# A change to a kernel

A Trainium2 kernel in raw Bass. Each change is traced through the code before it is run; then its result is given, and at the end why.

## The inputs

From the reference program:

~~~python
kernel_name = 'mk_early_fusion_d1_tok_img1024_r4_c33859'
~~~

The reference program's inputs, by name, type and shape:

~~~text
x: float32 [8, 64, 256, 4]
txt: float32 [8, 128, 256]
L0_tok_Wq_w: float32 [64, 64]
L0_tok_Wq_b: float32 [64]
L0_tok_Wk_w: float32 [64, 64]
L0_tok_Wk_b: float32 [64]
L0_tok_Wv_w: float32 [64, 64]
L0_tok_Wv_b: float32 [64]
L0_tok_w_bias: float32 [256, 256]
L0_tok_out_w: float32 [256, 256]
L0_tok_out_b: float32 [256]
L0_tok_ln_g: float32 [256]
L0_tok_ln_b: float32 [256]
L0_tok_local_mask: bool [256, 256]
L0_attn_W_in: float32 [256, 1024]
L0_attn_conv_w: float32 [512, 4]
L0_attn_conv_b: float32 [512]
L0_attn_W_x: float32 [512, 48]
L0_attn_W_dt: float32 [16, 512]
L0_attn_b_dt: float32 [512]
L0_attn_A_log: float32 [512, 16]
L0_attn_D: float32 [512]
L0_attn_W_out: float32 [512, 256]
L0_attn_gamma: float32 [256]
L0_attn_beta: float32 [256]
L0_ffn_norm_w: float32 [256]
L0_ffn_w_macro: float32 [4, 256]
L0_ffn_w_micro: float32 [4, 2, 256]
L0_ffn_w1: float32 [8, 512, 256]
L0_ffn_w2: float32 [8, 256, 512]
~~~

## The kernel

This version passes the check below. Parts that the changes do not touch are left out, as marked.

~~~python
from contextlib import ExitStack
import concourse.bass as bass
from concourse import mybir
F32 = mybir.dt.float32
BF16 = mybir.dt.bfloat16
F16 = mybir.dt.float16
I32 = mybir.dt.int32
ACT = mybir.ActivationFunctionType
ALU = mybir.AluOpType
AX = mybir.AxisListType.X
P = 128
B, F, L, H = 8, 64, 256, 4
LT = 128
D = H * F
T = L + LT
TB = T // P
LB = L // P
KB = D // P
DIN = 2 * D
M = DIN // P
S = 16
R = D // 16
TAPS = 4
G, EPG = 4, 2
E = G * EPG
FF = 512
FB = FF // P
LOOPS = 2
NX = LOOPS * E
LOG = G + E
W_TOP = 2.0 ** 14
LN_EPS, RMS_EPS, TOP_EPS = 1e-5, 1e-6, 1e-9
# ... lines 33 to 69 stand in the diff
        def sb(name, shape, dt=F32):
            return ctx.enter_context(nc.sbuf_tensor(name, shape, dt))
        def pb(name, shape):
            return ctx.enter_context(nc.psum_tensor(name, shape, F32))
        sems = {}
        def sem(name):
            sems[name] = ctx.enter_context(nc.semaphore(name))
            return sems[name]
        W1 = sb("W1", [P, 2, E, KB, FF], F16)
        W2 = sb("W2", [P, E, FB, D])
        WIN = sb("WIN", [P, KB, 2 * DIN])
        WX = sb("WX", [P, M, P])
        WDT = sb("WDT", [R, DIN])
        WOUT = sb("WOUT", [P, M, D])
        OW = sb("OW", [P, KB, D])
        WQ = sb("WQ", [F + 1, 4 * F])
        EWT = sb("EWT", [P, LB, L])
        ROW = sb("ROW", [P, len(ROWS), D])
        CHAN = sb("CHAN", [P, M, CH])
# ... lines 89 to 93 left out
        WSCALE = sb("WSCALE", [P, KB])
# ... lines 95 to 100 left out
        X = sb("X", [F + 1, H, L])
        YTT = sb("YTT", [P, KB, L])
        H1 = sb("H1", [P, TB, D])
        X2 = sb("X2", [P, TB, D])
        X2T = sb("X2T", [P, KB, T])
        STAT = sb("STAT", [P, TB, 6])
        MV = sb("MV", [P, TB, 2])
        VE = sb("VE", [P, TB])
        RSTD = sb("RSTD", [P, TB])
        U = sb("U", [P, M, T])
        SZ = sb("SZ", [P, M, T])
        DT = sb("DT", [R, T])
        BC3 = sb("BC3", [P, T], BF16)
        DEL = sb("DEL", [P, M, T])
        DU = sb("DU", [P, M, T])
        Y = sb("Y", [P, M, T])
        DA = sb("DA", [P, 2, M, T])
        DB = sb("DB", [P, M, T])
        HS = sb("HS", [P, M, T])
        HC = sb("HC", [P, 2, M, T])
        XB, EX, CONV = DB, HS, HS
        OPE, LNO = HC[:, 0], HC[:, 1]
        scratch = HC[:, :, :, :].rearrange("p a m t -> p (a m t)")
        EK = scratch[:, 0:1024].rearrange("p (b n) -> p b n", b=LB)
        SG = scratch[:, 1024:1536].rearrange("p (b n) -> p b n", b=LB)
        RES = scratch[:, 1536:2048].rearrange("p (b n) -> p b n", b=LB)
# ... lines 127 to 132 left out
        Z = sb("Z", [P, TB, D])
        ZN = sb("ZN", [P, TB, D])
        OUT = scratch[:, 0:TB * D].rearrange("p (b n) -> p b n", b=TB)
        ZNT = sb("ZNT", [P, LOOPS, 2, KB, T], F16)
        HH = sb("HH", [P, 2, FB, T])
        STAGE = HH[:, :, :, :].rearrange("p a f t -> p (a f t)").rearrange("p (s k n) -> p s k n", s=3, k=KB)
        SS = sb("SS", [P, TB])
        SSE = sb("SSE", [P, TB])
# ... lines 141 to 147 left out
        TOP = sb("TOP", [P, 6, TB, G])
        TS = sb("TS", [P, 2, TB])
        YS = sb("YS", [P, TB, D])
        COMB = sb("COMB", [P, LOOPS, TB, E])
        HP = pb("HP", [P, 2, 512])
        YP = pb("YP", [P, 2, 512])
# ... lines 154 to 162 stand in the diff
        prepared = ctx.enter_context(nc.semaphore("prepared"))
        prep_chain = ctx.enter_context(nc.semaphore("prep_chain"))
        arrived = ctx.enter_context(nc.semaphore("arrived"))
# ... lines 166 to 171 stand in the diff
        proj_done = sem("proj_done")
        q_exped = sem("q_exped")
        k_exped = sem("k_exped")
        kv_made = sem("kv_made")
        res_made = sem("res_made")
# ... lines 177 to 184 left out
        var4, rstd4 = sem("var4"), sem("rstd4")
        h1_scaled = sem("h1_scaled")
        h1_made = sem("h1_made")
        x2_made = sem("x2_made")
# ... lines 189 to 194 stand in the diff
        dbc_done = sem("dbc_done")
        dt_copied = sem("dt_copied")
        bc_split = sem("bc_split")
        delta_done = sem("delta_done")
        xb_made = sem("xb_made")
# ... lines 200 to 208 left out
        hc_made = sem("hc_made")
        y_summed = sem("y_summed")
# ... lines 211 to 217 stand in the diff
        zn_turned = [sem(f"zn_turned{j}") for j in range(LOOPS)]
        znt_high = [sem(f"znt_high{j}") for j in range(LOOPS)]
        znt_low = [sem(f"znt_low{j}") for j in range(LOOPS)]
        logits_done = [sem(f"logits_done{j}") for j in range(LOOPS)]
# ... lines 222 to 233 stand in the diff
        y_scaled = sem("y_scaled")
        y_added = sem("y_added")
        out_made = sem("out_made")
        stored = sem("stored")
        first, last = min(s.num for s in sems.values()), max(s.num for s in sems.values())
# ... lines 239 to 251 left out
        def _(sp):
            loads = [(WQ[:, :], w_qkv), (EWT[:, :, :], w_bias_t), (OW[:, :, :], out_w),
                     (ROW[:, :, :], rows), (IDENT[:, :], ident), (WIN[:, :, :], w_in),
                     (CHAN[:, :, :], chan), (WX[:, :, :], w_x), (WDT[:, :], w_dt), (WOUT[:, :, :], w_out),
# ... lines 256 to 282 stand in the diff
                            oi = out[i - 1].rearrange("(b p) d -> p b d", p=P)
                        else:
                            oi = out[bass.ds(i - 1, 1), :, :].rearrange("a (b p) d -> p (a b) d", p=P)
                        eng.dma_start(oi, OUT[:, :, :]).then_inc(stored, 16)
                        eng.wait_ge(stored, 16)
            def meet_sp(eng, i):
                turn = i + 1 if isinstance(i, int) else eng.snap(i + 1)
                eng.sem_inc(arrived, 1)
                eng.wait_ge(go, turn)
                eng.sem_inc(sp_seen, 1)
            run(sp, emit, meet_sp)
# ... lines 294 to 324 stand in the diff
                        pe.wait_ge(q_exped, LB)
                        for tb in range(LB):
                            for s in range(LB):
                                mm = mix_matmul(MP[:, tb, :], EWT[:, s, tb * P:(tb + 1) * P], EK[:, s, :], s, LB)
                            mm.then_inc(mixed, 1)
# ... lines 330 to 336 left out
                    elif stage == "mix_out":
# ... lines 338 to 342 left out
                        mm.then_inc(out_projected, 1)
                    elif stage == "turn_x2":
                        pe.wait_ge(x2_made, 1)
                        for kb in range(KB):
                            for tb in range(TB):
# ... lines 348 to 379 stand in the diff
                        mix_matmul(MP[:, k % 2, 0:T], PICK[:, k:k + 1].to_broadcast([P, P]), BC3[:, :], 0, 1)
                        if k >= 2:
                            pe.wait_ge(hc_made, k - 1)
                        mix_matmul(MP[:, 2 + k % 2, 0:T], PICK[:, S + k:S + k + 1].to_broadcast([P, P]), BC3[:, :], 0, 1)\
                            .then_inc(bc_cast, 1)
                    elif stage == "mamba_out":
                        pe.wait_ge(y_gated, 1)
                        for tb in range(TB):
                            for m in range(M):
                                mm = mix_matmul(MP[:, tb // 2, (tb % 2) * D:(tb % 2 + 1) * D],
                                                Y[:, m, tb * P:(tb + 1) * P], WOUT[:, m, :], m, M)
# ... lines 391 to 403 stand in the diff
                                for j, (a, b) in enumerate(((0, 0), (0, 1), (1, 0))):
                                    mm = mix_matmul(LGP[k][:, tb * LOG:(tb + 1) * LOG],
                                                    ZNT[:, k, a, kb, tb * P:(tb + 1) * P],
# ... lines 407 to 426 stand in the diff
            act.wait_ge(weights_in, 16 * 14)
            act.wait_ge(prep_chain, 1)
            nc.scalar.activation(EWT[:, :, :], EWT[:, :, :], ACT.Exp).then_inc(prepared, 1)
            nc.scalar.activation(CHAN[:, :, C_A:], CHAN[:, :, C_A:], ACT.Exp).then_inc(prep_chain, 1)
            act.wait_ge(prep_chain, 2)
# ... lines 432 to 446 stand in the diff
                                             ACT.Copy).then_inc(ytt_copied, 1)
# ... lines 448 to 461 stand in the diff
                    elif stage == "delta":
# ... lines 463 to 474 stand in the diff
                        if k == 0:
                            act.wait_ge(del_made, 1)
                        if k >= 2:
                            act.wait_ge(scanned, k - 1)
                        for m in range(M):
                            ins = nc.scalar.activation(DA[:, k % 2, m, 1:], DEL[:, m, 1:], ACT.Exp,
# ... lines 481 to 513 stand in the diff
                        act.wait_ge(w1_in[(E + k) % 3], 16 * ((E + k) // 3 + 1))
                        for kb in range(KB):
                            nc.scalar.activation(W1[:, 0, k, kb, :], STAGE[:, (E + k) % 3, kb, :], ACT.Copy,
                                                 scale=WSCALE[:, kb:kb + 1]).then_inc(w1_high, 1)
# ... lines 518 to 524 left out
        def _(dve):
# ... lines 526 to 537 left out
            def emit(dve, i, mamba, experts):
                count = [0]
                def link(ins):
                    count[0] += 1
                    ins.then_inc(v_chain, 1)
                    dve.wait_ge(v_chain, count[0])
# ... lines 544 to 557 left out
                def normalise(dst, src, blocks, rstd):
                    dve.wait_ge(rstd, 1)
                    for tb in range(blocks):
                        ins = v.tensor_scalar(dst[:, tb, :], src[:, tb, :], MV[:, tb, 0:1], RSTD[:, tb:tb + 1],
                                              ALU.subtract, ALU.mult)
                        if tb < blocks - 1:
# ... lines 564 to 572 stand in the diff
                def wide(ap):
# ... lines 574 to 589 stand in the diff
                        link(v.scalar_tensor_tensor(out=DD[:, :, :], in0=SG[:, :, :], scalar=1.0,
                                                    in1=MP[:, 0:LB, D:], op0=ALU.add, op1=ALU.mult))
                        link(v.reciprocal(DD[:, :, :], DD[:, :, :]))
                        v.tensor_tensor(YT[:, :, :], DD[:, :, :], MP[:, 0:LB, 0:D], ALU.mult).then_inc(yt_made, 1)
                    elif stage == "mix_out":
                        dve.wait_ge(out_projected, 1)
# ... lines 596 to 621 stand in the diff
                            a, b = 32 * q, 32 * q + 32
                            src = MP[a:b, 2, 0:T]
# ... lines 624 to 646 left out
                    elif stage == "scan":
# ... lines 648 to 657 left out
                        v.tensor_tensor_scan(wide(HS[:, :, :]), wide(DA[:, k % 2]), wide(DB[:, :, :]), 0.0,
                                             ALU.mult, ALU.add).then_inc(scanned, 1)
                        dve.wait_ge(scanned, k + 1)
                        if k >= 2:
                            dve.wait_ge(y_summed, k - 1)
                        v.tensor_tensor(HC[:, k % 2], HS[:, :, :],
# ... lines 664 to 670 stand in the diff
                                             MP[:, 0, :].rearrange("p (b n) -> p b n", b=2), ALU.add))
                        link(v.tensor_tensor(X2[:, 2, :], X2[:, 2, :], MP[:, 1, 0:D], ALU.add))
                        variance(X2, var3)
                        link(normalise(X2, X2, TB, rstd3))
                        link(v.tensor_tensor(X2[:, :, :], X2[:, :, :],
                                             ROW[:, 3:4, :].to_broadcast([P, TB, D]), ALU.mult))
                        link(v.tensor_tensor(X2[:, :, :], X2[:, :, :],
# ... lines 678 to 683 stand in the diff
                    elif stage == "w1_max":
                        dve.wait_ge(w1_in[k % 3], 16 * (k // 3 + 1))
                        v.tensor_reduce(WMAX[:, k, :], STAGE[:, k % 3], AX, ALU.max, apply_absolute_value=True).then_inc(w1_maxed, 1)
                    elif stage == "w1_scale":
# ... lines 688 to 700 left out
                        v.tensor_tensor(WRF[:, :, :], WRF[:, :, :], WSCALE[:, :].unsqueeze(2).to_broadcast([P, KB, LOG]),
                                        ALU.mult).then_inc(w1_scaled, 1)
                        dve.wait_ge(w1_scaled, 1)
# ... lines 704 to 711 stand in the diff
                                            ALU.mult).then_inc(zn_made[k], 1)
                        dve.wait_ge(znt_high[k], 1)
                        v.tensor_tensor(ZNT[:, k, 1], ZTP[k][:, :, 0:T], ZNT[:, k, 0], ALU.subtract)\
                            .then_inc(znt_low[k], 1)
                    elif stage == "weigh":
# ... lines 717 to 757 left out
                        link(v.tensor_tensor(weight, lead, kept, ALU.mult))
                        link(v.tensor_tensor(second, micro[:, :, :, 1], micro[:, :, :, 0], ALU.is_gt))
# ... lines 760 to 767 stand in the diff
                    elif stage == "handover":
                        if experts:
# ... lines 770 to 773 left out
        def _(pool):
            pool.wait_ge(prepared, 3)
            def emit(pool, i, mamba, experts):
# ... lines 777 to 780 left out
                for stage, k in schedule(mamba, experts):
# ... lines 782 to 790 left out
                    elif stage == "states_in":
                        pool.wait_ge(u_made, M)
                        for m in range(M):
# ... lines 794 to 800 stand in the diff
                        g.tensor_tensor(Y[:, :, :], Y[:, :, :], HC[:, k % 2], ALU.add).then_inc(y_summed, 1)
# ... lines 802 to 812 stand in the diff
                    elif stage == "w1_scale":
# ... lines 814 to 827 stand in the diff
                pool.sem_clear(range(first, last + 1))
                pool.sem_clear(arrived)
# ... lines 830 to 834 left out
def kernel(**inputs):
# ... lines 836 to 857 left out
        pick[32 * q + np.arange(32), np.arange(32)] = 1.0
    lower = np.tril(np.ones((G, G), np.float32), -1).reshape(1, 1, G * G)
# ... lines 860 to 866 stand in the diff
        "mask_t": mask_words.view(np.int32)[..., 0],
# ... lines 868 to 884 left out
    args = [nc.dram_tensor(f"in_{k}", v.shape, mybir.dt.from_np(v.dtype), kind="ExternalInput").ap()
            for k, v in arrays.items()]
    args.append(nc.dram_tensor("out_h", (B, T, D), F32, kind="ExternalOutput").ap())
# ... lines 888 to 890 left out
~~~

## The check

Each version is built for the chip and then run in the instruction-level simulator with its race detector on. The run must end, and the outputs must be finite and agree with the reference within bounds. A version can fail by a data race, a semaphore race, a deadlock, NaN or inf, wrong values, a read of memory that it has not written, or a refusal by the build. The simulator fills memory that was never written with NaN and refuses most reads of bytes that still belong to an earlier tile. The race detector takes semaphore waits and drains, with what follows from them, as order. Queue order serves between TensorE's matmuls and transposes, except in the row-tile case below; on another engine it does not order a compute instruction's write after an earlier compute instruction's read, whatever the distance. It also counts as data races, when nothing orders them, two engines on one PSUM bank and 32-partition quadrant, reads included; two matmuls from different row tiles of one tiling mode into one bank and quadrant; and two Pool instructions in which different Q7 cores both read or both write the same 16 partitions, the cores being counted from each operand's start partition. A wait on an engine's compute instruction covers its earlier compute instructions. Most reads of SBUF or PSUM bytes last written under another tensor's name are refused, padding included.

## Change 1, to the kernel above

~~~diff
--- before.py
+++ after.py
@@ -33,37 +33,54 @@
 ROWS = ("out_b", "ln_g", "ln_b", "gamma", "beta")
 C_CONV, C_CONVB, C_BDT, C_D, C_A = 0, TAPS, TAPS + 1, TAPS + 2, TAPS + 3
 CH = TAPS + 3 + S
+BESIDE = [
+    (0, "project", 0), (0, "project", 1), (2, "mix", 0), (5, "turn_mixed", 0), (6, "mix_out", 0),
+    (12, "turn_x2", 0), (13, "widen_x", 0), (13, "widen_x", 1), (13, "widen_x", 2), (13, "widen_x", 3),
+    (13, "u", 0), (13, "u", 1), (14, "u", 2), (15, "u", 3), (16, "states_in", 0), (17, "delta", 0),
+    (18, "widen_z", 0), (20, "ln", 0),
+] + [(20 + 2 * k, "scan", k) for k in range(S)] + [(57, "mamba_out", 0), (62, "route", 0), (62, "logits", 0)]
 def schedule(mamba, experts):
-    head = ["project", "mix", "turn_mixed", "mix_out", None, "turn_x2", "widen_x", "widen_z", "states_in", "delta"]
-    head = [[(name, 0)] if name else [] for name in head]
-    scans = [[("scan", k)] for k in range(S)]
-    tail = [[("mamba_out", 0)], [], [("route", 0), ("weigh", 0)]]
+    beside = [(at, name, k) for at, name, k in BESIDE if mamba]
+    steps = [("load", 0)] if mamba else []
     if not experts:
-        steps = [("load", 0)] + sum(head, [])
-        for k in range(S):
-            steps += scans[k] + [("w1_max", k) if k < E else ("w1_split", k - E)]
-            if k == E - 1:
-                steps.append(("w1_scale", 0))
-        return steps + sum(tail, []) + [("handover", 0)]
-    first, second = [("up", 0)], [("up", E), ("weigh", 1)]
-    for n in range(1, E):
-        first += [("up", n), ("down", n - 1)]
-        second += [("up", E + n), ("down", E + n - 1)]
-    first += [("down", E - 1), ("route", 1)]
-    second += [("down", 2 * E - 1)]
-    beside = head + [[]] + scans[0:3] + [[]] * (len(first) - len(head) - 4)
-    beside += scans[3:4] + [scans[4][:]] + [scans[5] + scans[6]] + scans[7:]
-    beside += [[]] + tail
-    if not mamba:
-        beside = []
-    steps = [("load", 0)] if mamba else []
-    both = first + second
-    for n in range(max(len(both), len(beside))):
-        steps += both[n:n + 1]
-        if n == len(both) - 1:
-            steps.append(("store", 0))
-        steps += beside[n] if n < len(beside) else []
-    return steps + ([("handover", 0)] if mamba else [])
+        order = [(name, k) for _, name, k in beside]
+        at = order.index(("mix", 0))
+        for e in range(E):
+            order.insert(at, ("w1_max", e))
+            at += 1 + e % 2
+        order.insert(order.index(("turn_x2", 0)), ("w1_scale", 0))
+        at = order.index(("turn_x2", 0)) + 1
+        for e in range(E):
+            order.insert(at, ("w1_split", e))
+            at += 2
+        steps += order
+    else:
+        units = []
+        for n in range(1, NX + 1):
+            ups = [("up", n, 0), ("up", n, 1)] if n < NX else []
+            downs = [("down", n - 1, 0), ("down", n - 1, 1)]
+            if n == E:
+                units += downs + [("route", 1)] + ups[:1] + [("logits", 1)] + ups[1:] + [("weigh", 1)]
+            else:
+                for j in range(2):
+                    units += ups[j:j + 1] + downs[j:j + 1]
+        units.append(("store", 0))
+        done = 0
+        for unit in units:
+            while beside and beside[0][0] <= done:
+                steps.append(beside.pop(0)[1:])
+            steps.append(unit)
+            done += unit[0] in ("up", "down")
+        steps += [one[1:] for one in beside]
+    steps = [one if len(one) == 2 else (one[0], one[1:]) for one in steps]
+    if mamba:
+        steps += [("up", (NX, 0)), ("up", (NX, 1)), ("weigh", 0), ("handover", 0)]
+    placed = []
+    for name, k in steps:
+        placed.append((name, k))
+        if name == "scan" and k:
+            placed.append(("sum_y", k - 1))
+    return placed
 def fusion_kernel(nc, x, txt, w_qkv, w_bias_t, mask_t, out_w, rows, w_in, chan, w_x, w_dt, w_out,
                   w_route, norm_w, w1, w2, ident, pick, lower, out):
     with ExitStack() as ctx:
@@ -154,9 +171,11 @@
         MP = pb("MP", [P, 4, 512])
         def y_out(tb):
             return YP[:, tb // 2, (tb % 2) * D:(tb % 2 + 1) * D]
+        BANKS = (3, 0, 1, 3)
         ZTP = (MP[:, 2:4], HP)
         LGP = (MP[:, 1, D:D + TB * LOG], YP[:, 1, D:D + TB * LOG])
         weights_in = ctx.enter_context(nc.semaphore("weights_in"))
+        first_x_in = ctx.enter_context(nc.semaphore("first_x_in"))
         w2_in = ctx.enter_context(nc.semaphore("w2_in"))
         mask_in = ctx.enter_context(nc.semaphore("mask_in"))
         v_prep = ctx.enter_context(nc.semaphore("v_prep"))
@@ -166,6 +185,7 @@
         go = ctx.enter_context(nc.semaphore("go"))
         sp_seen = ctx.enter_context(nc.semaphore("sp_seen"))
         x_in = sem("x_in")
+        txt_in = sem("txt_in")
         v_chain = sem("v_chain")
         s_chain = sem("s_chain")
         g_chain = sem("g_chain")
@@ -189,6 +209,7 @@
         x2_turned = sem("x2_turned")
         x2t_copied = sem("x2t_copied")
         widened = sem("widened")
+        z_widened = sem("z_widened")
         conv_done = sem("conv_done")
         u_made = sem("u_made")
         sz_made = sem("sz_made")
@@ -211,7 +232,6 @@
         y_gated = sem("y_gated")
         mamba_projected = sem("mamba_projected")
         h2_copied = sem("h2_copied")
-        squares = [sem(f"squares{j}") for j in range(LOOPS)]
         ms_made = [sem(f"ms_made{j}") for j in range(LOOPS)]
         rms_made = [sem(f"rms_made{j}") for j in range(LOOPS)]
         zn_made = [sem(f"zn_made{j}") for j in range(LOOPS)]
@@ -222,12 +242,13 @@
         lg_shifted = [sem(f"lg_shifted{j}") for j in range(LOOPS)]
         lg_exped = [sem(f"lg_exped{j}") for j in range(LOOPS)]
         weighed = [sem(f"weighed{j}") for j in range(LOOPS)]
+        squares = sem("squares")
         z_made = sem("z_made")
         w1_in = [sem(f"w1_in{j}") for j in range(3)]
         w1_maxed = sem("w1_maxed")
         top_in, top_out = sem("top_in"), sem("top_out")
         w1_scaled = sem("w1_scaled")
-        w1_high, w1_timed, w1_low = sem("w1_high"), sem("w1_timed"), sem("w1_low")
+        w1_high, w1_low = sem("w1_high"), sem("w1_low")
         hidden = sem("hidden")
         silued = sem("silued")
         y_done = sem("y_done")
@@ -256,27 +277,31 @@
                      (WRF[:, :, :], w_route), (NW[:, :], norm_w), (PICKF[:, :], pick), (LOWER[:, :, :], lower),
                      ]
             sp.dma_start(MASK, mask_t).then_inc(mask_in, 16)
+            sp.dma_start(X[0:F, :, :], x[0]).then_inc(first_x_in, 16)
             for dst, src in loads:
                 sp.dma_start(dst, src).then_inc(weights_in, 16)
             def emit(eng, i, mamba, experts):
                 for stage, _k in schedule(mamba, experts):
                     if stage == "load":
-                        if isinstance(i, int):
-                            xi, ti = x[i], txt[i]
-                        else:
-                            xi = x[bass.ds(i, 1), :, :, :].rearrange("a c h l -> (a c) h l")
-                            ti = txt[bass.ds(i, 1), :, :].rearrange("a t d -> (a t) d")
+                        ti = txt[i] if isinstance(i, int) else txt[bass.ds(i, 1), :, :].rearrange("a t d -> (a t) d")
+                        eng.dma_start(H1[:, LB, :], ti).then_inc(txt_in, 16)
+                    if stage == "turn_mixed":
+                        eng.wait_ge(proj_done, LB)
+                        xi = x[i + 1] if isinstance(i, int) else \
+                            x[bass.ds(i + 1, 1), :, :, :].rearrange("a c h l -> (a c) h l")
                         eng.dma_start(X[0:F, :, :], xi).then_inc(x_in, 16)
-                        eng.dma_start(H1[:, LB, :], ti).then_inc(x_in, 16)
                     if stage in ("w1_max", "w1_split"):
                         n = _k + (E if stage == "w1_split" else 0)
                         if 3 <= n < E + 3:
                             eng.wait_ge(w1_maxed, n - 2)
                         if n >= E + 3:
-                            eng.wait_ge(w1_low, n - E - 2)
+                            eng.wait_ge(w1_low, KB * (n - E - 2))
                         eng.dma_start(STAGE[:, n % 3], w1[:, _k]).then_inc(w1_in[n % 3], 16)
-                        if n == E - 1:
-                            eng.dma_start(W2[:, :, :, :], w2).then_inc(w2_in, 16)
+                    if stage == "mamba_out" and not experts:
+                        eng.dma_start(W2[:, :, :, :], w2).then_inc(w2_in, 16)
+                        eng.wait_ge(w2_in, 16)
+                    if stage == "handover":
+                        eng.wait_ge(x_in, 16)
                     if stage == "store":
                         eng.wait_ge(out_made, 1)
                         if isinstance(i, int):
@@ -294,31 +319,30 @@
         @block.tensor
         def _(pe):
             pe.wait_ge(prepared, 3)
+            pe.wait_ge(first_x_in, 16)
             def emit(pe, i, mamba, experts):
+                ahead = 1 if experts else NX
                 def mix_matmul(out_, lhsT, rhs, k, n):
                     return nc.tensor.matmul(out_, lhsT, rhs, start=(k == 0), stop=(k == n - 1))
-                def second_layer(n):
-                    e = n % E
-                    pe.wait_ge(silued, FB * (n + 1))
-                    for tb in range(TB):
-                        if tb % 2 == 0 and n % E:
-                            pe.wait_ge(y_scaled, TB * (n - 1 - n // E) + min(tb + 2, TB))
-                        if tb == 0 and n == E:
-                            pe.wait_ge(y_added, TB * n)
-                        if tb == 2 and n == E:
+                def second_layer(n, half):
+                    if n:
+                        pe.wait_ge(silued, FB * (n + 1 - ahead))
+                    if n % E:
+                        pe.wait_ge(y_scaled, TB * (n - 1 - n // E) + min(2 * half + 2, TB))
+                    if n == E:
+                        pe.wait_ge(y_added, TB * n)
+                        if half:
                             pe.wait_ge(lg_shifted[1], 2)
+                    for tb in range(2 * half, min(2 * half + 2, TB)):
                         for fb in range(FB):
-                            mm = mix_matmul(y_out(tb), HH[:, n % 2, fb, tb * P:(tb + 1) * P], W2[:, e, fb, :], fb, FB)
-                        if tb % 2 or tb == TB - 1:
-                            mm.then_inc(y_done, 1)
+                            mm = mix_matmul(y_out(tb), HH[:, n % 2, fb, tb * P:(tb + 1) * P], W2[:, n % E, fb, :], fb, FB)
+                    mm.then_inc(y_done, 1)
                 for stage, k in schedule(mamba, experts):
                     if stage == "project":
-                        pe.wait_ge(x_in, 32)
-                        for lb in range(LB):
-                            for h in range(H):
-                                mm = mix_matmul(MP[:, 2 * lb + h // 2, (h % 2) * D:(h % 2 + 1) * D],
-                                                X[:, h, lb * P:(lb + 1) * P], WQ[:, :], 0, 1)
-                            mm.then_inc(proj_done, 1)
+                        for h in range(H):
+                            mm = mix_matmul(MP[:, 2 * k + h // 2, (h % 2) * D:(h % 2 + 1) * D],
+                                            X[:, h, k * P:(k + 1) * P], WQ[:, :], 0, 1)
+                        mm.then_inc(proj_done, 1)
                     elif stage == "mix":
                         pe.wait_ge(kv_made, LB)
                         pe.wait_ge(res_made, LB)
@@ -348,32 +372,36 @@
                                 mm = nc.tensor.transpose(MP[:, kb, tb * P:(tb + 1) * P],
                                                          X2[:, tb, kb * P:(kb + 1) * P], IDENT[:, :])
                         mm.then_inc(x2_turned, 1)
-                    elif stage in ("widen_x", "widen_z"):
+                    elif stage == "widen_x":
                         pe.wait_ge(x2t_copied, 1)
-                        for m in range(M) if stage == "widen_x" else range(M, 2 * M):
-                            if m >= M:
-                                pe.wait_ge(conv_done, m - M + 1)
-                            for kb in range(KB):
-                                mm = mix_matmul(MP[:, (m + 2) % 4, 0:T], WIN[:, kb, m * P:(m + 1) * P],
-                                                X2T[:, kb, :], kb, KB)
-                            mm.then_inc(widened, 1)
+                        for kb in range(KB):
+                            mm = mix_matmul(MP[:, (k + 2) % 4, 0:T], WIN[:, kb, k * P:(k + 1) * P], X2T[:, kb, :], kb, KB)
+                        mm.then_inc(widened, 1)
                     elif stage == "states_in":
                         pe.wait_ge(u_made, M)
-                        pe.wait_ge(sz_made, 1)
                         for m in range(M):
                             mm = mix_matmul(MP[:, 2, 0:T], WX[:, m, :], U[:, m, :], m, M)
                         mm.then_inc(dbc_done, 1)
                     elif stage == "delta":
                         pe.wait_ge(dt_copied, 1)
-                        pe.wait_ge(sz_made, M)
                         for m in range(M):
                             if m == M - 1:
-                                pe.wait_ge(bc_split, 1)
-                            mix_matmul(MP[:, (m + 3) % 4, 0:T], WDT[:, m * P:(m + 1) * P], DT[:, :], 0, 1)\
+                                pe.wait_ge(xb_made, 1)
+                            mix_matmul(MP[:, BANKS[m], 0:T], WDT[:, m * P:(m + 1) * P], DT[:, :], 0, 1)\
                                 .then_inc(delta_done, 1)
+                    elif stage == "widen_z":
+                        for m in range(M):
+                            if m < M - 1:
+                                pe.wait_ge(xb_made, M if m == 0 else m + 1)
+                            else:
+                                pe.wait_ge(sz_made, 1)
+                            for kb in range(KB):
+                                mm = mix_matmul(MP[:, BANKS[m], 0:T], WIN[:, kb, (M + m) * P:(M + m + 1) * P],
+                                                X2T[:, kb, :], kb, KB)
+                            mm.then_inc(z_widened, 1)
                     elif stage == "scan":
                         if k == 0:
-                            pe.wait_ge(xb_made, M)
+                            pe.wait_ge(sz_made, M)
                             pe.wait_ge(bc_split, 1)
                         if k >= 2:
                             pe.wait_ge(db_made, k - 1)
@@ -391,13 +419,14 @@
                         mm.then_inc(mamba_projected, 1)
                     elif stage == "route":
                         if k:
-                            pe.wait_ge(silued, FB * E)
+                            pe.wait_ge(silued, FB * (E - ahead))
                         for tb in range(TB):
                             pe.wait_ge(zn_made[k], tb + 1)
                             for kb in range(KB):
                                 mm = nc.tensor.transpose(ZTP[k][:, kb, tb * P:(tb + 1) * P],
                                                          ZN[:, tb, kb * P:(kb + 1) * P], IDENT[:, :])
                         mm.then_inc(zn_turned[k], 1)
+                    elif stage == "logits":
                         pe.wait_ge(znt_low[k], 1)
                         for tb in range(TB):
                             for kb in range(KB):
@@ -407,20 +436,20 @@
                                                     WR[:, b, kb, :], 3 * kb + j, 3 * KB)
                         mm.then_inc(logits_done[k], 1)
                     elif stage == "up":
-                        loop = k // E
-                        if k == 0:
-                            pe.wait_ge(w2_in, 16)
-                        for fb in range(FB):
-                            n = FB * k + fb
-                            if n % (FB * E) >= 2:
-                                pe.wait_ge(silued, n - 1)
+                        n, half = k
+                        if half == 0 and n % E == 0:
+                            pe.wait_ge(znt_low[n // E % LOOPS], 1)
+                        for fb in (2 * half, 2 * half + 1):
+                            before = FB * (n - ahead) + fb - 2
+                            if before >= 0 and (n % E or half):
+                                pe.wait_ge(silued, before + 1)
                             for kb in range(KB):
                                 for j, (a, b) in enumerate(((0, 0), (0, 1), (1, 0))):
-                                    mm = mix_matmul(HP[:, fb % 2, 0:T], W1[:, a, k % E, kb, fb * P:(fb + 1) * P],
-                                                    ZNT[:, loop, b, kb, :], 3 * kb + j, 3 * KB)
+                                    mm = mix_matmul(HP[:, fb % 2, 0:T], W1[:, a, n % E, kb, fb * P:(fb + 1) * P],
+                                                    ZNT[:, n // E % LOOPS, b, kb, :], 3 * kb + j, 3 * KB)
                             mm.then_inc(hidden, 1)
                     elif stage == "down":
-                        second_layer(k)
+                        second_layer(*k)
             run(pe, emit, meet)
         @block.scalar
         def _(act):
@@ -432,15 +461,15 @@
             nc.scalar.mul(CHAN[:, :, C_A:], CHAN[:, :, C_A:], -1.0).then_inc(prepared, 1)
             act.wait_ge(prepared, 3)
             def emit(act, i, mamba, experts):
+                ahead = 1 if experts else NX
                 for stage, k in schedule(mamba, experts):
                     if stage == "project":
-                        for lb in range(LB):
-                            act.wait_ge(proj_done, lb + 1)
-                            pj = MP[:, 2 * lb:2 * lb + 2, :].rearrange("p b (h n) -> p (b h) n", n=D)
-                            nc.scalar.activation(EK[:, lb, D:].rearrange("p (h n) -> p h n", h=H), pj[:, :, F:2 * F],
-                                                 ACT.Exp).then_inc(k_exped, 1)
-                            nc.scalar.activation(SG[:, lb, :].rearrange("p (h n) -> p h n", h=H), pj[:, :, 0:F],
-                                                 ACT.Exp, scale=-1.0).then_inc(q_exped, 1)
+                        act.wait_ge(proj_done, k + 1)
+                        pj = MP[:, 2 * k:2 * k + 2, :].rearrange("p b (h n) -> p (b h) n", n=D)
+                        nc.scalar.activation(EK[:, k, D:].rearrange("p (h n) -> p h n", h=H), pj[:, :, F:2 * F],
+                                             ACT.Exp).then_inc(k_exped, 1)
+                        nc.scalar.activation(SG[:, k, :].rearrange("p (h n) -> p h n", h=H), pj[:, :, 0:F],
+                                             ACT.Exp, scale=-1.0).then_inc(q_exped, 1)
                     elif stage == "turn_mixed":
                         act.wait_ge(yt_turned, 1)
                         nc.scalar.activation(YTT[:, :, :].rearrange("p k t -> p (k t)"), MP[:, 2, :],
@@ -448,14 +477,13 @@
                     elif stage == "turn_x2":
                         act.wait_ge(x2_turned, 1)
                         nc.scalar.activation(X2T[:, :, :], MP[:, 0:KB, 0:T], ACT.Copy).then_inc(x2t_copied, 1)
-                    elif stage == "widen_x":
-                        for m in range(M):
-                            act.wait_ge(conv_done, m + 1)
-                            nc.scalar.activation(U[:, m, :], CONV[:, m, :], ACT.Silu).then_inc(u_made, 1)
+                    elif stage == "u":
+                        act.wait_ge(conv_done, k + 1)
+                        nc.scalar.activation(U[:, k, :], CONV[:, k, :], ACT.Silu).then_inc(u_made, 1)
                     elif stage == "widen_z":
                         for m in range(M):
-                            act.wait_ge(widened, M + m + 1)
-                            nc.scalar.activation(SZ[:, m, :], MP[:, (m + 2) % 4, 0:T], ACT.Silu).then_inc(sz_made, 1)
+                            act.wait_ge(z_widened, m + 1)
+                            nc.scalar.activation(SZ[:, m, :], MP[:, BANKS[m], 0:T], ACT.Silu).then_inc(sz_made, 1)
                     elif stage == "states_in":
                         act.wait_ge(dbc_done, 1)
                         nc.scalar.activation(DT[:, :], MP[0:R, 2, 0:T], ACT.Copy).then_inc(dt_copied, 1)
@@ -463,12 +491,13 @@
                         act.wait_ge(u_made, M)
                         for m in range(M):
                             act.wait_ge(delta_done, m + 1)
-                            nc.scalar.activation(XB[:, m, :], MP[:, (m + 3) % 4, 0:T], ACT.Identity,
+                            nc.scalar.activation(XB[:, m, :], MP[:, BANKS[m], 0:T], ACT.Identity,
                                                  bias=CHAN[:, m, C_BDT:C_BDT + 1]).then_inc(xb_made, 1)
                         act.wait_ge(xb_made, M)
                         nc.scalar.activation(EX[:, :, :], XB[:, :, :], ACT.Abs).then_inc(s_chain, 1)
                         act.wait_ge(s_chain, 1)
                         nc.scalar.activation(EX[:, :, :], EX[:, :, :], ACT.Exp, scale=-1.0).then_inc(ex_made, 1)
+                    elif stage == "ln":
                         act.wait_ge(ope_made, 1)
                         nc.scalar.activation(LNO, OPE, ACT.Ln).then_inc(ln_made, 1)
                     elif stage == "scan":
@@ -481,33 +510,35 @@
                                                        scale=CHAN[:, m, C_A + k:C_A + k + 1])
                         ins.then_inc(da_made, 1)
                     elif stage == "route":
-                        if not k:
-                            act.wait_ge(z_made, 1)
-                        for tb in range(TB):
-                            if k:
-                                act.wait_ge(y_added, TB * (E - 1) + tb + 1)
-                            nc.scalar.activation(ZN[:, tb, :], (Z if k else X2)[:, tb, :], ACT.Square,
-                                                 accum_out=SS[:, tb:tb + 1]).then_inc(squares[k], 1)
+                        for tb in range(TB if k else 0):
+                            act.wait_ge(y_added, TB * (E - 1) + tb + 1)
+                            nc.scalar.activation(ZN[:, tb, :], Z[:, tb, :], ACT.Square,
+                                                 accum_out=SS[:, tb:tb + 1]).then_inc(squares, 1)
                         act.wait_ge(zn_turned[k], 1)
                         nc.scalar.activation(ZNT[:, k, 0], ZTP[k][:, :, 0:T], ACT.Copy).then_inc(znt_high[k], 1)
                     elif stage == "weigh":
                         act.wait_ge(lg_shifted[k], 2)
                         nc.scalar.activation(PR[:, :, :], LG[:, :, :], ACT.Exp).then_inc(lg_exped[k], 1)
-                    elif stage == "down" and k % E < E - 1:
-                        for tb in range(TB):
-                            act.wait_ge(y_done, 2 * k + tb // 2 + 1)
-                            if k:
-                                act.wait_ge(y_added, TB * (k - 1) + tb + 1)
-                            if k == E and tb == 0:
+                    elif stage == "down" and k[0] % E < E - 1:
+                        n, half = k
+                        for tb in range(2 * half, min(2 * half + 2, TB)):
+                            act.wait_ge(y_done, 2 * n + half + 1)
+                            if n:
+                                act.wait_ge(y_added, TB * (n - 1) + tb + 1)
+                            if n == E and tb == 0:
                                 act.wait_ge(weighed[1], 1)
                             nc.scalar.activation(YS[:, tb, :], y_out(tb), ACT.Copy,
-                                                 scale=COMB[:, k // E, tb, k % E:k % E + 1]).then_inc(y_scaled, 1)
+                                                 scale=COMB[:, n // E, tb, n % E:n % E + 1]).then_inc(y_scaled, 1)
                     elif stage == "up":
-                        if k >= 2:
-                            act.wait_ge(y_done, 2 * (k - 1))
-                        for fb in range(FB):
-                            act.wait_ge(hidden, FB * k + fb + 1)
-                            nc.scalar.activation(HH[:, k % 2, fb, :], HP[:, fb % 2, 0:T], ACT.Silu,
+                        n, half = k
+                        if half == 0:
+                            if experts and n >= 2:
+                                act.wait_ge(y_done, 2 * (n - 1))
+                            if not experts:
+                                act.wait_ge(w1_low, KB * E)
+                        for fb in (2 * half, 2 * half + 1):
+                            act.wait_ge(hidden, FB * (n - ahead) + fb + 1)
+                            nc.scalar.activation(HH[:, n % 2, fb, :], HP[:, fb % 2, 0:T], ACT.Silu,
                                                  scale=UNSCALE[:, 0:1]).then_inc(silued, 1)
                     elif stage == "w1_split":
                         act.wait_ge(w1_scaled, 1)
@@ -564,9 +595,9 @@
                             ins.then_inc(v_chain, 1)
                             count[0] += 1
                     return ins
-                def add_expert(n):
-                    for tb in range(TB):
-                        dve.wait_ge(y_done, 2 * n + tb // 2 + 1)
+                def add_expert(n, half):
+                    for tb in range(2 * half, min(2 * half + 2, TB)):
+                        dve.wait_ge(y_done, 2 * n + half + 1)
                         dve.wait_ge(y_added, TB * n)
                         v.scalar_tensor_tensor(out=Z[:, tb, :], in0=y_out(tb), scalar=COMB[:, n // E, tb, n % E:n % E + 1],
                                                in1=Z[:, tb, :], op0=ALU.mult, op1=ALU.add).then_inc(y_added, 1)
@@ -574,16 +605,15 @@
                     return ap.rearrange("p m t -> p (m t)")
                 for stage, k in schedule(mamba, experts):
                     if stage == "project":
-                        for lb in range(LB):
-                            pj = MP[:, 2 * lb:2 * lb + 2, :].rearrange("p b (h n) -> p (b h) n", n=D)
-                            dve.wait_ge(k_exped, lb + 1)
-                            dve.wait_ge(q_exped, lb + 1)
-                            v.tensor_tensor(EK[:, lb, 0:D].rearrange("p (h n) -> p h n", h=H),
-                                            EK[:, lb, D:].rearrange("p (h n) -> p h n", h=H),
-                                            pj[:, :, 2 * F:3 * F], ALU.mult).then_inc(kv_made, 1)
-                            v.tensor_tensor(RES[:, lb, :].rearrange("p (h n) -> p h n", h=H),
-                                            ROW[:, 0, :].rearrange("p (h n) -> p h n", h=H),
-                                            pj[:, :, 3 * F:4 * F], ALU.add).then_inc(res_made, 1)
+                        pj = MP[:, 2 * k:2 * k + 2, :].rearrange("p b (h n) -> p (b h) n", n=D)
+                        dve.wait_ge(k_exped, k + 1)
+                        dve.wait_ge(q_exped, k + 1)
+                        v.tensor_tensor(EK[:, k, 0:D].rearrange("p (h n) -> p h n", h=H),
+                                        EK[:, k, D:].rearrange("p (h n) -> p h n", h=H),
+                                        pj[:, :, 2 * F:3 * F], ALU.mult).then_inc(kv_made, 1)
+                        v.tensor_tensor(RES[:, k, :].rearrange("p (h n) -> p h n", h=H),
+                                        ROW[:, 0, :].rearrange("p (h n) -> p h n", h=H),
+                                        pj[:, :, 3 * F:4 * F], ALU.add).then_inc(res_made, 1)
                     elif stage == "mix":
                         dve.wait_ge(q_exped, LB)
                         dve.wait_ge(mixed, LB)
@@ -596,26 +626,25 @@
                         dve.wait_ge(res_made, LB)
                         link(v.tensor_tensor(H1[:, 0:LB, :], RES[:, :, :],
                                              MP[:, 3, :].rearrange("p (b n) -> p b n", b=LB), ALU.add))
-                        dve.wait_ge(x_in, 32)
+                        dve.wait_ge(txt_in, 16)
                         variance(H1, var1)
                         normalise(X2, H1, LB, rstd1).then_inc(h1_scaled, 1)
                         dve.wait_ge(h1_made, 1)
                         variance(H1, var2)
                         normalise(X2, H1, TB, rstd2).then_inc(x2_made, 1)
                     elif stage == "widen_x":
-                        for m in range(M):
-                            dve.wait_ge(widened, m + 1)
-                            xin = MP[:, (m + 2) % 4, 0:T]
-                            link(v.tensor_scalar(CONV[:, m, :], xin, CHAN[:, m, TAPS - 1:TAPS],
-                                                 CHAN[:, m, C_CONVB:C_CONVB + 1], ALU.mult, ALU.add))
-                            for j in range(1, TAPS):
-                                ins = v.scalar_tensor_tensor(out=CONV[:, m, j:], in0=xin[:, 0:T - j],
-                                                             scalar=CHAN[:, m, TAPS - 1 - j:TAPS - j],
-                                                             in1=CONV[:, m, j:], op0=ALU.mult, op1=ALU.add)
-                                if j < TAPS - 1:
-                                    link(ins)
-                                else:
-                                    ins.then_inc(conv_done, 1)
+                        dve.wait_ge(widened, k + 1)
+                        xin = MP[:, (k + 2) % 4, 0:T]
+                        link(v.tensor_scalar(CONV[:, k, :], xin, CHAN[:, k, TAPS - 1:TAPS],
+                                             CHAN[:, k, C_CONVB:C_CONVB + 1], ALU.mult, ALU.add))
+                        for j in range(1, TAPS):
+                            ins = v.scalar_tensor_tensor(out=CONV[:, k, j:], in0=xin[:, 0:T - j],
+                                                         scalar=CHAN[:, k, TAPS - 1 - j:TAPS - j],
+                                                         in1=CONV[:, k, j:], op0=ALU.mult, op1=ALU.add)
+                            if j < TAPS - 1:
+                                link(ins)
+                            else:
+                                ins.then_inc(conv_done, 1)
                     elif stage == "states_in":
                         dve.wait_ge(dt_copied, 1)
                         for q in (1, 2, 3):
@@ -664,7 +693,8 @@
                                         MP[:, 2 + k % 2, 0:T].unsqueeze(1).to_broadcast([P, M, T]), ALU.mult)\
                             .then_inc(hc_made, 1)
                     elif stage == "mamba_out":
-                        dve.wait_ge(y_summed, S)
+                        dve.wait_ge(y_summed, S - 1)
+                        link(v.tensor_tensor(Y[:, :, :], Y[:, :, :], HC[:, (S - 1) % 2], ALU.add))
                         v.tensor_tensor(Y[:, :, :], Y[:, :, :], SZ[:, :, :], ALU.mult).then_inc(y_gated, 1)
                         dve.wait_ge(mamba_projected, 1)
                         link(v.tensor_tensor(X2[:, 0:2, :], X2[:, 0:2, :],
@@ -678,6 +708,10 @@
                                              ROW[:, 4:5, :].to_broadcast([P, TB, D]), ALU.add))
                         link(v.tensor_tensor(H1[:, :, :], H1[:, :, :], X2[:, :, :], ALU.add))
                         variance(H1, var4)
+                        dve.wait_ge(rstd4, 1)
+                        link(v.tensor_tensor(SSE[:, :], MV[:, :, 1], RSTD[:, :], ALU.mult))
+                        link(v.tensor_tensor(SSE[:, :], SSE[:, :], RSTD[:, :], ALU.mult))
+                        v.tensor_scalar(SSE[:, :], SSE[:, :], RMS_EPS, None, ALU.add).then_inc(ms_made[0], 1)
                         normalise(X2, H1, TB, rstd4).then_inc(z_made, 1)
                         dve.wait_ge(z_made, 1)
                         dve.wait_ge(v_chain, count[0])
@@ -704,8 +738,10 @@
                         link(v.tensor_copy(WR[:, 0], WRF[:, :, :]))
                         link(v.tensor_tensor(WR[:, 1], WRF[:, :, :], WR[:, 0], ALU.subtract))
                     elif stage == "route":
-                        dve.wait_ge(squares[k], TB)
-                        v.tensor_scalar(SSE[:, :], SS[:, :], 1.0 / D, RMS_EPS, ALU.mult, ALU.add).then_inc(ms_made[k], 1)
+                        if k:
+                            dve.wait_ge(squares, TB)
+                            v.tensor_scalar(SSE[:, :], SS[:, :], 1.0 / D, RMS_EPS, ALU.mult, ALU.add)\
+                                .then_inc(ms_made[1], 1)
                         dve.wait_ge(rms_made[k], 1)
                         for tb in range(TB):
                             v.tensor_scalar(ZN[:, tb, :], (Z if k else X2)[:, tb, :], RMS[:, tb:tb + 1], None,
@@ -760,8 +796,15 @@
                         comb = COMB[:, k].rearrange("p b (g e) -> p b g e", e=EPG)
                         link(v.tensor_tensor(comb[:, :, :, 1], second, weight, ALU.mult))
                         v.tensor_tensor(comb[:, :, :, 0], weight, comb[:, :, :, 1], ALU.subtract).then_inc(weighed[k], 1)
-                    elif stage == "down" and k % E == E - 1:
-                        add_expert(k)
+                    elif stage == "w1_split":
+                        dve.wait_ge(w1_high, KB * (k + 1))
+                        slot = STAGE[:, (E + k) % 3]
+                        for kb in range(KB):
+                            v.scalar_tensor_tensor(out=W1[:, 1, k, kb, :], in0=slot[:, kb, :], scalar=WSCALE[:, kb:kb + 1],
+                                                   in1=W1[:, 0, k, kb, :], op0=ALU.mult, op1=ALU.subtract)\
+                                .then_inc(w1_low, 1)
+                    elif stage == "down" and k[0] % E == E - 1:
+                        add_expert(*k)
                     elif stage == "store":
                         dve.wait_ge(y_added, TB * NX)
                         v.tensor_tensor(OUT[:, :, :], H2[:, :, :], Z[:, :, :], ALU.add).then_inc(out_made, 1)
@@ -794,7 +837,7 @@
                             g.tensor_scalar(Y[:, m, :], U[:, m, :], CHAN[:, m, C_D:C_D + 1], None, ALU.mult)\
                                 .then_inc(y_started, 1)
                         pool.wait_ge(y_started, M)
-                    elif stage == "scan":
+                    elif stage == "sum_y":
                         pool.wait_ge(hc_made, k + 1)
                         if k:
                             pool.wait_ge(y_summed, k)
@@ -802,11 +845,12 @@
                     elif stage == "mamba_out":
                         power(RSTD[:, :], VE[:, :], var3, rstd3, 1)
                         power(RSTD[:, :], VE[:, :], var4, rstd4, 1)
-                    elif stage == "down" and k % E < E - 1:
-                        for tb in range(TB):
-                            pool.wait_ge(y_scaled, TB * (k - k // E) + tb + 1)
-                            if k:
-                                pool.wait_ge(y_added, TB * (k - 1) + tb + 1)
+                    elif stage == "down" and k[0] % E < E - 1:
+                        n, half = k
+                        for tb in range(2 * half, min(2 * half + 2, TB)):
+                            pool.wait_ge(y_scaled, TB * (n - n // E) + tb + 1)
+                            if n:
+                                pool.wait_ge(y_added, TB * (n - 1) + tb + 1)
                             g.tensor_tensor(Z[:, tb, :], Z[:, tb, :], YS[:, tb, :], ALU.add).then_inc(y_added, 1)
                     elif stage == "route":
                         power(RMS[:, :], SSE[:, :], ms_made[k], rms_made[k], 1)
@@ -814,14 +858,6 @@
                         pool.wait_ge(top_in, 1)
                         g.partition_all_reduce(TOPW[:, 1:2], TOPW[:, 0:1], P, bass.bass_isa.ReduceOp.max)\
                             .then_inc(top_out, 1)
-                    elif stage == "w1_split":
-                        pool.wait_ge(w1_high, KB * (k + 1))
-                        slot = STAGE[:, (E + k) % 3]
-                        for kb in range(KB):
-                            g.tensor_scalar(slot[:, kb, :], slot[:, kb, :], WSCALE[:, kb:kb + 1], None,
-                                            ALU.mult).then_inc(w1_timed, 1)
-                        pool.wait_ge(w1_timed, KB * (k + 1))
-                        g.tensor_tensor(W1[:, 1, k], slot, W1[:, 0, k], ALU.subtract).then_inc(w1_low, 1)
             def meet_pool(pool, i):
                 pool.wait_ge(arrived, 4)
                 pool.drain()
@@ -860,7 +896,7 @@
     mask_words = np.zeros((P, LB, L, 4), np.uint8)
     mask_words[..., 0] = _blocks(t["tok_local_mask"].T)
     arrays = {
-        "x": a["x"].transpose(0, 1, 3, 2),
+        "x": np.concatenate([a["x"], a["x"][:1]]).transpose(0, 1, 3, 2),
         "txt": a["txt"],
         "w_qkv": w_qkv,
         "w_bias_t": _blocks(t["tok_w_bias"].T),
~~~

### Trace

1. The hunks in order.
 - `schedule`: rewritten around `BESIDE`. Stages split: `project` k, `widen_x` k, `u` k, `up` (n, half), `down` (n, half). New `logits`, `ln`, `sum_y`. `up` NX and `weigh` 0 move to the end of a mamba pass.
 - PSUM map: `BANKS = (3, 0, 1, 3)` for `delta` and `widen_z`.
 - Semaphores: `first_x_in`, `txt_in`, `z_widened` are new; `squares` becomes single; `w1_timed` goes.
 - SP: x is prefetched as `x[i + 1]` at `turn_mixed`, txt goes on `txt_in`, W2 is loaded at `mamba_out`.
 - PE: `second_layer` by halves, `widen_z` after `delta`, `up` with `ahead`.
 - ACT: the same splits; `ln` apart; squares only for loop 1; `up` waits on `w1_low` in the prologue.
 - DVE: `add_expert` by halves; the last Y sum taken from Pool; SSE from MV and RSTD; `w1_split` low part.
 - Pool: `sum_y` replaces `scan`; `w1_split` removed.
 - Host: x padded by one batch.

2. Prologue order. The inserts run: `at` = 2 for w1_max 0, 3 for 1, 5 for 2, 6 for 3, 8, 9, 11, 12. The result is project 0, project 1, max 0, max 1, mix, max 2, max 3, turn_mixed, max 4, max 5, mix_out, max 6, max 7, w1_scale, turn_x2, then split 0, widen_x 0, split 1, and so on to split 7, u 3, states_in. All splits precede `delta`. Could DVE, held in `delta` for `ln_made`, starve a split that ACT needs before `ln`? No, since no split stands between `delta` and `ln`.

3. STAGE reuse. SP for n = 11 waits `w1_low` ≥ KB*(11-8-2) = 2. DVE posts KB = 2 per split, so this is split 0, which held slot 8 % 3 = 2, the slot of n = 11. DVE's wait on `w1_high` also covers ACT's read of that slot. For n = 8 to 10 `w1_maxed` reaches 6, 7, 8, which closes the older tenants. HH aliases STAGE: the prologue `up` on ACT waits `w1_low` ≥ 16, after every split. Closed.

4. Expert counts. With `ahead` 1, up n posts silued to FB*n. down 1 waits 4, down 15 waits 60. down 0 reads `HH[:, 0]`, made by up 16 before the meeting of the engines. up 16 half 0 skips the HP wait, but down 15 on PE already waited for silued 60. In the prologue `before` is fb - 16*0 - 2: negative for half 0, then 0 and 1, waiting for 1 and 2. Good.

5. YP and `y_scaled`. down 9 half 0 waits 3*(9-1-1)+2 = 23: experts 0 to 6 give 21 and expert 8's first two give 23. down 8 half 0 waits `y_added` 24, half 1 also `lg_shifted[1]` 2, which clears the logits in YP bank 1. `add_expert` 7 reads YP before `zn_made[1]`, hence before logits 1. The HP transposes of route 1 wait silued 28, and up 8 waits `znt_low[1]`. No collision is left here.

6. MP banks. `states_in` uses bank 2. `delta` writes 3, 0, 1, then 3 again after `xb_made` 1. `widen_z` m = 0 takes bank 3 after `xb_made` 4, m = 1 and 2 follow it, and m = 3 waits `sz_made` 1. scan 0 waits `sz_made` 4 and `bc_split` 1 before banks 0 and 2. DVE's quadrant reads stay in bank 2, which no `delta` matmul touches. Closed.

7. Input prefetch. The X load waits `proj_done` 2, so PE has read the old batch. The handover waits `x_in` 16 on SP before SP announces itself. The padded x makes `x[i + 1]` legal at the last batch. W2 is awaited by SP likewise. PE's first project is covered by `first_x_in` 16.

8. Pool's Y chain. `sum_y` k - 1 follows scan k for k = 1 to 15, so Pool runs k = 0 to 14 and `y_summed` ends at 15. DVE's scan k waits `y_summed` k - 1 before rewriting `HC[:, k % 2]`: for k = 15 it waits 14, meaning sums 0 to 13, and slot 1 was last held by k = 13. That is right.

9. The taken-over sum. In `mamba_out` DVE runs `dve.wait_ge(y_summed, S - 1)` and then `link(v.tensor_tensor(Y[:, :, :], Y[:, :, :], HC[:, (S - 1) % 2], ALU.add))`, which reads `HC[:, 1]`. Who wrote it? DVE's own scan 15, `v.tensor_tensor(HC[:, k % 2], HS[:, :, :], ...` with `.then_inc(hc_made, 1)`, bringing `hc_made` to 16. Does the wait reach that write? `y_summed` = 15 comes from `sum_y` 14, and Pool there does `pool.wait_ge(hc_made, k + 1)`, which is 15. So only scan 14's product is covered, not scan 15's.

10. Does another wait cover it? PE's largest is `pe.wait_ge(hc_made, k - 1)` = 14 at scan 15. PE's `mamba_out` waits `y_gated`, which is later. `dve.wait_ge(scanned, k + 1)` stands before the HC write. `link` waits after its own instruction, and the HC write is not linked. The end of the scan branch and the start of `mamba_out` are both printed, with no wait between them.

11. Does DVE do something else in between? In the prologue the tail is scan 15, `sum_y` 14, `mamba_out`; DVE has no branch for `sum_y`, so the two instructions are neighbours on its queue. With experts, scan 15 stands at 50 and `mamba_out` at 57; the units between are ups and downs of experts 12 to 14, none of them DVE's. So the write and the read are adjacent there too.

12. Does queue order suffice? The Trainium skill's VectorE page says the pipeline drain does not make a same-engine read after a write safe, with stale tail columns measured between two consecutive operations without a semaphore. The detector takes waits and drains as order. Before the change `y_summed` ≥ 16 required Pool to have seen `hc_made` 16, so that wait carried the order; it is now one short of it.

13. Remaining places. SSE: DVE waits `rstd4` before reading RSTD, the two products are linked, and Pool sees the result through `ms_made[0]`. `w1_split` on DVE has two fp32 or fp16 SBUF inputs and a per-partition scalar, which is legal. OUT lies in `HC[:, 0]`, and sum 14 is done by then. SZ reaches DVE through PE's `sz_made` wait and the scan matmuls.

14. Weighing. The counts, banks and prefetch close. The one fault is the unordered read of `HC[:, 1]` after DVE's own scan 15 product, present on every schedule and met first in the prologue. The forecast is a data race in SBUF.

Verdict before the run: it fails with a data race (chance of passing: 6 in 100).

### Result

The version failed with a data race.

~~~text
RaceCondition: Single-core race (core 0)
READ(HC) without proper synchronization with prior op WRITE(HC) which is DVE instruction #144, but this READ is only synchronized with DVE instructions through #143.
Prior Instruction I-3152 : DVE TensorTensor wait:S[y_summed]>=14 out=[dt.float32@HC_set+1536:[[3072, 128], [1, 1536]]] in=[dt.float32@HS_set:[[1536, 128], [1, 1536]], dt.float32@MP_set+1536:[[2048, 128], [0, 4], [1, 384]]] op=AluOpType.mult  update:S[hc_made]++1
Current Instruction I-3154 : DVE TensorTensor wait:S[y_summed]>=15 out=[dt.float32@Y_set:[[1536, 128], [1, 1536]]] in=[dt.float32@Y_set:[[1536, 128], [1, 1536]], dt.float32@HC_set+1536:[[3072, 128], [1, 1536]]] op=AluOpType.add  update:S[v_chain]++1
~~~

## Trying a fix

Steps 9 to 12 already found this fault. I-3152 is scan 15's product into `HC[:, 1]` (offset 1536), DVE #144; I-3154 is the sum in `mamba_out`, ordered only through #143 by `y_summed` >= 15. The repair is to make DVE wait for its own `hc_made` to reach `S`.

~~~diff
--- before.py
+++ after.py
@@ -695,4 +695,5 @@
                     elif stage == "mamba_out":
                         dve.wait_ge(y_summed, S - 1)
+                        dve.wait_ge(hc_made, S)
                         link(v.tensor_tensor(Y[:, :, :], Y[:, :, :], HC[:, (S - 1) % 2], ALU.add))
                         v.tensor_tensor(Y[:, :, :], Y[:, :, :], SZ[:, :, :], ALU.mult).then_inc(y_gated, 1)
~~~

Each scan adds one to `hc_made`, so 16 is reached exactly when scan 15's product has finished. DVE waits on an increment already in its queue, so no deadlock arises, and no semaphore is added. The wait on `y_summed` stays and orders Pool's last write of `Y`. The remaining risk is a second fault in this large rewrite, in the later expert halves or the loop handover, which this early stop hid. Chance of passing: 85 in 100.

The patched version passed the check.

The run confirms that one wait clears the race and that no second fault stood behind it in the simulator; the patched version was not run on a chip. The patch cures the fault: DVE now waits for its own last product, and `y_summed` still guards Pool's last write of `Y`. The last sum stays on DVE, as the change intended, and nothing of the change is given up. One clause of the try is off: `y_summed` >= 15 covers only scan 14's product, and the order through #143 comes from `dve.wait_ge(scanned, k + 1)`, which stands in front of scan 15's product.

## Why change 1 failed

The deciding rule is the check's: waits and drains give order, and neighbouring places on DVE's queue do not. Before the change, Pool made the last sum itself after waiting for scan 15's product, so DVE's wait for Pool also carried the order of its own write. The Trainium skill's VectorE page measured stale reads between unsynchronized operations on trn2. Whether a chip would read stale data in this instruction pair is not shown.

The trace in hindsight. Steps 8 to 10 and 12 decided it.

Step 11 misnames the units between positions 50 and 57: they are halves of up 13, 14 and 15 and of down 12 and 13, so up 15 is missing from its range. None is DVE's, so the two instructions stay neighbours. Step 14's "every schedule" is too wide: a schedule without `mamba` has neither the scans nor `mamba_out`.

The patched version adds only the one wait, and its run met no fault in the banks, STAGE, the prefetch or the expert counts. Step 13 leaned partly on the left-out body of Pool's `power`, to which `route` passes SSE.

To carry over. When a step moves onto the Vector engine that produced its operand, check that a wait or a drain, direct or through another engine, still orders the read after the write; here the shortened wait on the former consumer covers one product fewer.
